# A change to a kernel

A Trainium2 kernel in raw Bass. Each change is traced through the code before it is run; then its result is given, and at the end why.

## The inputs

The reference program's inputs, by name, type and shape:

~~~text
L0_attn_a_x: float32 [2, 1024, 128]
L0_attn_a_w_qkv: float32 [384, 128]
L0_attn_a_w_proj: float32 [128, 128]
L0_attn_a_b_proj: float32 [128]
L0_attn_a_lambda_q1: float32 [4]
L0_attn_a_lambda_k1: float32 [4]
L0_attn_a_lambda_q2: float32 [4]
L0_attn_a_lambda_k2: float32 [4]
L0_attn_a_sub_norm_w: float32 [8]
L0_attn_b_Wq: float32 [128, 128]
L0_attn_b_Wk: float32 [128, 128]
L0_attn_b_Wv: float32 [128, 128]
L0_attn_b_Wo: float32 [128, 128]
L0_attn_b_bo: float32 [128]
L0_ffn_centroids: float32 [64, 128]
L0_ffn_expert_biases: float32 [64]
L0_ffn_Ws_up: float32 [128, 64]
L0_ffn_Ws_down: float32 [64, 128]
L0_ffn_W_up: float32 [64, 128, 64]
L0_ffn_W_down: float32 [64, 64, 128]
~~~

## The kernel

This version passes the check below. Parts that the changes do not touch are left out, as marked.

~~~python
from contextlib import ExitStack
import numpy as np
import concourse.bass as bass
from concourse import mybir
F32 = mybir.dt.float32
F32R = mybir.dt.float32r
BF16 = mybir.dt.bfloat16
ALU = mybir.AluOpType
ACT = mybir.ActivationFunctionType
AX_X = mybir.AxisListType.X
P = 128
BATCH, SEQ, DIM = 2, 1024, 128
NT = BATCH * SEQ // P
TB = SEQ // P
TOK = BATCH * SEQ
BANK = 512
NCH = TOK // BANK
# ... lines 18 to 22 left out
GPB = SUBS // R
NG = BATCH * GPB
# ... lines 25 to 32 left out
QPG = 2 * TB
NQ = NG * QPG
# ... lines 35 to 37 left out
LOOPS = (NQ - BODY) // BODY
# ... lines 39 to 41 left out
SCALE_B = float(1.0 / np.sqrt(HD_B))
S0 = HEADS_B
S1 = SEQ // S0
# ... lines 45 to 51 stand in the diff
        for key in quad_items(g):
            index[key] = len(index)
    return index
def quad_items(g):
    items = []
    if 0 <= g + LEAD < NQ:
        items.append(("max", g + LEAD, 0))
    if (g + 3) % QPG == 0 and 0 <= (g + 3) // QPG < NG:
        items.append(("shift", (g + 3) // QPG))
    if g >= 10 and (g - 10) % TB == 0 and (g - 10) // TB < 2 * NG:
        items.append(("out", (g - 10) // TB // 2, (g - 10) // TB % 2))
    if 0 <= g + LEAD < NQ:
# ... lines 64 to 66 left out
ITEMS_PER_BODY = 2 * BODY + 2 + 4
def ring_order(names):
    return {n: i for i, n in enumerate(names)}
# ... lines 70 to 118 stand in the diff
SIDE_ITEM = ring_order([st for k in SIDE_STEPS for st in SIDE[k] if st[0] in (
    "heads_T", "proj", "x_T", "affinity", "gate_T", "y_T", "gram", "gram_k", "q_k", "energy", "mix_T", "v_mix",
# ... lines 121 to 126 stand in the diff
                 w_q, w_k, w_v, w_o, b_o, cent, e_bias, ws_up, ws_down, w_up, w_down, out):
    ctx = ExitStack()
    with ctx:
        used = {}
        def sb(name, shape, dt=F32, where=ctx):
            used[where] = used.get(where, 0) + int(np.prod(shape[1:])) * (2 if dt == BF16 else 4)
            return where.enter_context(nc.sbuf_tensor(name, shape, dt))
        def sem(name):
            return ctx.enter_context(nc.semaphore(name))
        X = sb("X", [P, NT, DIM])
        XC = sb("XC", [P, NT, DIM])
# ... lines 138 to 144 stand in the diff
        WSDH = sb("WSDH", [P, DIM], F32R); WSDL = sb("WSDL", [P, DIM], F32R)
        SEL = sb("SEL", [P, PAIRS * P], F32R)
        ident = sb("ident", [P, P]); identb = sb("identb", [P, P], BF16)
        WQKV = sb("WQKV", [P, 3, DIM]); WPRJ = sb("WPRJ", [P, DIM]); CENT = sb("CENT", [E, DIM])
        WT = sb("WT", [P, 4, DIM])
        CT = sb("CT", [P, E]); WVT = sb("WVT", [P, DIM])
        T8 = sb("T8", [P, HD_B]); H16 = sb("H16", [P, HEADS_B])
        BLK = sb("BLK", [P, DIM])
        WB = sb("WB", [P, 4, DIM])
        BPROJ = sb("BPROJ", [P, DIM]); BO = sb("BO", [P, DIM]); EBIAS = sb("EBIAS", [P, E])
# ... lines 155 to 162 stand in the diff
        O = XT[:].rearrange("p (g t v) -> p g t v", g=NG, t=TB)
        kept = used[ctx]
        prep = ExitStack()
        RAWU = sb("RAWU", [P, E * F], where=prep); RAWD = sb("RAWD", [P, PAIRS * DIM], where=prep)
        PARTS = sb("PARTS", [P, 3, 2, TOK], BF16, where=prep)
        R1 = XC[:, 0:2 * BANK // DIM, :].rearrange("p t c -> p (t c)").rearrange("p (j n) -> p j n", j=2)
        SELF = SQ
# ... lines 170 to 173 left out
        PR = sb("PR", [P, PRING, R, BANK], where=attn)
        KB = sb("KB", [P, 2, R, SEQ], BF16, where=attn)
        QB = sb("QB", [P, 2, SEQ], BF16, where=attn)
        VG = sb("VG", [P, 2, TB, 2, STRIP], where=attn)
        OTS = sb("OTS", [P, 2, BANK], where=attn)
        SHP = sb("SHP", [P, 2, 3 * R * TB], BF16, where=attn)
        SHT = sb("SHT", [3 * R * TB, 2, P], BF16, where=attn)
        ZERO = sb("ZERO", [P, R * TB], where=attn)
        front = used[attn]
        QA = sb("QA", [P, 2, R, SEQ], BF16, where=attn)
        KA = sb("KA", [P, 2, SEQ], BF16, where=attn)
# ... lines 185 to 192 stand in the diff
        EN = sb("EN", [P, HEADS_B]); en_m = sb("en_m", [P, 1]); en_s = sb("en_s", [P, 1]); en_r = sb("en_r", [P, 1])
        MIXT = sb("MIXT", [P, DIM]); MIX = sb("MIX", [P, DIM]); VMIX = sb("VMIX", [P, BATCH, DIM])
        VP = sb("VP", [P, BATCH, S0, S1]); RT = sb("RT", [P, BATCH, SEQ])
        sb("gap", [P, (front - (used[ctx] - kept)) // 4])
        XH = sb("XH", [P, TOK], F32R); XL = sb("XL", [P, TOK], F32R)
        CWT = sb("CWT", [P, 2, BANK], F32R)
# ... lines 199 to 205 stand in the diff
        mixed_d = nc.dram_tensor("mixed_d", (BATCH, S0, HEADS_B, HD_B, S1), F32, kind="Internal").ap()
        shift_d = nc.dram_tensor("shift_d", (2, 3, R, SEQ), BF16, kind="Internal").ap()
        ld_x, ld_w, ld_mix, ld_exp, ld_b = (sem(n) for n in ("ld_x", "ld_w", "ld_mix", "ld_exp", "ld_b"))
        ident_ok, identb_ok, const_ok, sel_f, sel_r = (sem(n) for n in ("ident_ok", "identb_ok", "const_ok", "sel_f", "sel_r"))
# ... lines 210 to 216 stand in the diff
        w_hi, w_lo = sem("w_hi"), sem("w_lo")
        xb_ok = sem("xb_ok")
        qa_ld = [sem(f"qa_ld{u}") for u in range(2)]
        kb_ld = [sem(f"kb_ld{u}") for u in range(2)]
        m_full, m_free, s_full, p_ready = (sem(n) for n in ("m_full", "m_free", "s_full", "p_ready"))
# ... lines 222 to 231 stand in the diff
        z_full, silu_ok, c_full, hf_ok = (sem(n) for n in ("z_full", "silu_ok", "c_full", "hf_ok"))
        hh_ok, hl_ok, down_ok = sem("hh_ok"), sem("hl_ok"), sem("down_ok")
        y_evac = sem("y_evac")
        blk_ok, en_in, en_exp, mix_in = (sem(n) for n in ("blk_ok", "en_in", "en_exp", "mix_in"))
        mix_w = [sem(f"mix_w{b}") for b in range(BATCH)]
        mix_r = [sem(f"mix_r{b}") for b in range(BATCH)]
        stored = sem("stored")
        block = ctx.enter_context(nc.Block())
        @block.sync
        def _(sp):
# ... lines 242 to 249 left out
            sp.dma_start(EBIAS[:], e_bias.partition_broadcast(P)).then_inc(ld_mix, 16)
# ... lines 251 to 313 left out
            for b in range(BATCH):
                sp.wait_ge(side_free, SIDE_ITEM["v_all", 2 * b + 1] + 1)
# ... lines 316 to 321 left out
            for c in range(NCH):
                sp.wait_ge(side_free, SIDE_ITEM["y_T", NCH + c] + 1)
# ... lines 324 to 326 left out
        def _(pool):
            nsteps = [0]
            def link(ins):
                nsteps[0] += 1
                ins.then_inc(pool_step, 1)
                pool.wait_ge(pool_step, nsteps[0])
            link(nc.gpsimd.memset(ident[:], 0.0))
            nc.gpsimd.affine_select(out=ident[:], in_=ident[:], compare_op=ALU.not_equal, fill=1.0, base=0,
# ... lines 335 to 344 left out
            pool.wait_ge(ident_ok, 1)
            nc.gpsimd.tensor_copy(identb[:], ident[:]).then_inc(identb_ok, 1)
# ... lines 347 to 352 stand in the diff
            pool.wait_ge(sq_ok, 1)
            pool.wait_ge(ve_ok, 1)
            for h in range(2):
# ... lines 356 to 359 left out
                for base in (0, -E):
                    ins = nc.gpsimd.affine_select(out=sel, in_=sel, compare_op=ALU.not_equal, fill=1.0,
                                                  base=base - h * PAIRS, pattern=[[-2, PAIRS // 2], [-1, 2], [0, F]],
# ... lines 363 to 373 left out
            def values(u, g):
                pool.wait_ge(a_free, A_ITEM["va", NCH - 1] + 1)
                nc.gpsimd.tensor_copy(
                    VG[:, u, :, :, 0:VD],
                    VALL[:, bass.ds(g, 1), :, :].rearrange("p o t (h d) -> p (o t) h d", d=VD)).then_inc(v_cp, 1)
            def shift_parts(i, s):
                pool.wait_ge(m_free, i * ITEMS_PER_BODY + (ITEM["max", QPG * s + QPG - 1, 1] + 1))
                u, w = s % 2, R * TB
                nc.gpsimd.tensor_tensor(SHP[:, u, 0:w], NEGMAX[:, u, :], ZERO[:], op=ALU.add).then_inc(sh_split, 1)
                pool.wait_ge(sh_split, i * 8 + (4 * s + 1))
                nc.gpsimd.tensor_tensor(SHR[:], NEGMAX[:, u, :], SHP[:, u, 0:w], op=ALU.subtract).then_inc(sh_split, 1)
                pool.wait_ge(sh_split, i * 8 + (4 * s + 2))
                nc.gpsimd.tensor_tensor(SHP[:, u, w:2 * w], SHR[:], ZERO[:], op=ALU.add).then_inc(sh_split, 1)
                pool.wait_ge(sh_split, i * 8 + (4 * s + 3))
                nc.gpsimd.tensor_tensor(SHP[:, u, 2 * w:3 * w], SHR[:], SHP[:, u, w:2 * w], op=ALU.subtract).then_inc(sh_split, 1)
# ... lines 389 to 397 left out
            shift_parts(0, NG - 1)
            for where in SIDE_STEPS:
                for stage, arg in SIDE[where]:
# ... lines 401 to 406 stand in the diff
                        pool.wait_ge(rms_step, arg + 1)
                        nc.gpsimd.tensor_tensor(
                            XC[:, arg * TB:(arg + 1) * TB, :].rearrange("p t (g v) -> p t g v", v=2 * VD),
                            heads.rearrange("p g t v -> p t g v"),
                            SUBW[:].rearrange("p j v -> p (j v)").unsqueeze(1).unsqueeze(1).to_broadcast([P, TB, GPB, 2 * VD]),
                            op=ALU.mult).then_inc(heads_ok, 1)
                    elif stage == "x_T" and arg[0] == "f":
# ... lines 414 to 419 stand in the diff
                        nc.gpsimd.tensor_tensor(tiles, tiles, BO[:].unsqueeze(1).to_broadcast([P, 4, DIM]), op=ALU.add).then_inc(x_biased, 1)
        @block.scalar
        def _(act):
            def evac(key, dst, src):
                n = A_ITEM[key]
                act.wait_ge(a_full, n + 1)
                nc.scalar.activation(dst, src(n % 4), ACT.Copy).then_inc(a_free, 1)
# ... lines 427 to 429 left out
            nc.scalar.activation(CT[:], PS[:, n % 4, 0:E], ACT.Copy)
            nc.scalar.activation(WVT[:], PS[:, n % 4, E:E + DIM], ACT.Copy).then_inc(a_free, 1)
            act.wait_ge(lam_in, 1)
# ... lines 433 to 440 stand in the diff
                for j in range(2):
                    n, cols = D_ITEM["qk", j, c], slice(c * BANK, (c + 1) * BANK)
                    act.wait_ge(d_full, n + 1)
                    nc.scalar.activation(PARTS[:, 0, j, cols], PS[:, 4 + n % 4, :], ACT.Copy).then_inc(qk_hi, 1)
                    act.wait_ge(qk_r1, n + 1)
                    nc.scalar.activation(PARTS[:, 1, j, cols], R1[:, n % 2, :], ACT.Copy).then_inc(qk_mid, 1)
# ... lines 447 to 452 left out
            for dst, src in ((WUH, RAWU), (WDH, RAWD), (WSUH, RAWSU), (WSDH, RAWSD)):
                nc.scalar.activation(dst[:], src[:], ACT.Copy).then_inc(w_hi, 1)
            for h in range(2):
                act.wait_ge(sel_f, h + 1)
                half = PAIRS // 2 * P
                nc.scalar.activation(SEL[:, h * half:(h + 1) * half], SELF[:].rearrange("p t c -> p (t c)"), ACT.Copy).then_inc(sel_r, 1)
# ... lines 459 to 461 left out
            def exp_quad(i, s):
# ... lines 463 to 465 left out
                for r in range(R):
# ... lines 467 to 469 left out
                    if r == 1 and s >= 9 and (s - 9) % TB == 0:
                        evac_out(i, s)
            def evac_out(i, s):
                g, half = (s - 9) // QPG, (s - 9) // TB % 2
# ... lines 474 to 477 left out
                nc.scalar.activation(OTS[:, half, :], PS[:, 7, :], ACT.Copy).then_inc(o_evac, 1)
            def side_evac(item, dst, src, func=ACT.Copy):
                act.wait_ge(side_full, SIDE_ITEM[item] + 1)
                nc.scalar.activation(dst, src, func).then_inc(side_free, 1)
            def side(where):
                bank = TAIL_BANK if isinstance(where, int) else SIDE_BANK
                for item in SIDE.get(where, ()):
                    stage, arg = item
                    if stage == "rms_squares":
                        act.wait_ge(o_done, 2 * GPB * (arg + 1) + 1)
                        if arg:
                            act.wait_ge(rms_r_ok, arg)
# ... lines 490 to 504 stand in the diff
                        if arg[0] == "b" or arg[1] >= NCH:
                            act.wait_ge(xl_ok, arg[1] % NCH + 1)
                        if arg[0] == "b":
                            nc.scalar.activation(XT[:, cols], PS[:, bank, :], ACT.Copy).then_inc(side_free, 1)
                        else:
                            nc.scalar.activation(XT[:, cols], PS[:, bank, :], ACT.Copy)
                            nc.scalar.activation(XH[:, cols], PS[:, bank, :], ACT.Copy).then_inc(xh_ok, 1)
                            act.wait_ge(xh_ok, arg[1] + 1)
                            act.sem_inc(side_free, 1)
                    elif stage == "affinity":
                        side_evac(item, AFF, PS[:, bank, 0:4 * E].rearrange("p (t e) -> p t e", e=E))
                        act.wait_ge(side_free, SIDE_ITEM[item] + 1)
                        nc.scalar.activation(EX, AFF, ACT.Sigmoid).then_inc(ex_ok, 1)
                    elif stage == "gate_T":
                        side_evac(item, CWT[:, arg % 2, :], PS[:, bank, :])
                    elif stage == "soft_exp":
                        act.wait_ge(en_in, arg + 1)
                        nc.scalar.activation(EN[:], EN[:], ACT.Exp, scale=SCALE_B).then_inc(en_exp, 1)
                    elif stage == "v_all":
# ... lines 524 to 531 left out
            for s in range(NQ - BODY + HEAD_Q, NQ):
                exp_quad(0, s)
                side(s)
# ... lines 535 to 550 stand in the diff
                    act.wait_ge(z_full, g + 1)
# ... lines 552 to 563 stand in the diff
            chunk_sum(2 * NCH - 1)
            side((2 * NCH, 0))
        @block.vector
        def _(dve):
            nsteps = [0]
            def link(ins):
# ... lines 570 to 580 stand in the diff
                nc.vector.tensor_tensor(XC[:], X[:], ln_m[:].unsqueeze(2).to_broadcast([P, NT, DIM]), op=ALU.subtract).then_inc(xc_ok, 1)
# ... lines 582 to 590 stand in the diff
            dve.wait_ge(ident_ok, 1)
            link(nc.vector.tensor_reduce(T8[:], ident[:].rearrange("p (a d) -> p d a", d=HD_B), axis=AX_X, op=ALU.add))
            link(nc.vector.tensor_reduce(H16[:], ident[:].rearrange("p (a d) -> p a d", d=HD_B), axis=AX_X, op=ALU.add))
            nc.vector.tensor_copy(BLK[:].rearrange("p (a d) -> p a d", d=HD_B),
                                  H16[:].unsqueeze(2).to_broadcast([P, HEADS_B, HD_B])).then_inc(blk_ok, 1)
            dve.wait_ge(ld_mix, 16 * 9)
            for j in range(2):
                link(nc.vector.tensor_tensor(lam_p[:, j, :], LAM[:, 2 * j, :], LAM[:, 2 * j + 1, :], op=ALU.mult))
            nc.vector.tensor_reduce(lam_s[:], lam_p[:], axis=AX_X, op=ALU.add).then_inc(lam_in, 1)
            link(nc.vector.tensor_scalar(SUBW[:], SUBW[:], 1.0 - LAMBDA_INIT, None, ALU.mult))
# ... lines 601 to 603 left out
            link(nc.vector.tensor_tensor(neg_lam[:], lam_e[:, 1:2], lam_e[:, 0:1], op=ALU.subtract))
            link(nc.vector.tensor_scalar(neg_lam[:], neg_lam[:], -LAMBDA_INIT, None, ALU.add))
            for c in range(NCH):
                for j in range(2):
                    n, cols = D_ITEM["qk", j, c], slice(c * BANK, (c + 1) * BANK)
                    dve.wait_ge(qk_hi, n + 1)
                    nc.vector.tensor_tensor(R1[:, n % 2, :], PS[:, 4 + n % 4, :], PARTS[:, 0, j, cols], op=ALU.subtract).then_inc(qk_r1, 1)
                    dve.wait_ge(qk_r1, n + 1)
                    dve.wait_ge(qk_mid, n + 1)
                    nc.vector.tensor_tensor(PARTS[:, 2, j, cols], R1[:, n % 2, :], PARTS[:, 1, j, cols], op=ALU.subtract).then_inc(qk_lo, 1)
                    dve.wait_ge(qk_lo, n + 1)
            for n, (dst, src, hi) in enumerate(((WUL, RAWU, WUH), (WDL, RAWD, WDH), (WSUL, RAWSU, WSUH), (WSDL, RAWSD, WSDH))):
                dve.wait_ge(w_hi, n + 1)
                nc.vector.tensor_tensor(dst[:], src[:], hi[:].bitcast(F32), op=ALU.subtract).then_inc(w_lo, 1)
# ... lines 618 to 620 left out
            def max_quad(i, s):
                at = i * ITEMS_PER_BODY
                for key in quad_items(s):
# ... lines 624 to 632 left out
                    elif key[0] == "shift":
# ... lines 634 to 636 left out
                        nc.vector.tensor_copy(SHT[:, ga % 2, :], PS[0:3 * R * TB, e, 0:P // 2].bitcast(BF16)).then_inc(m_free, 1)
                    else:
# ... lines 639 to 643 left out
                        nc.vector.reciprocal(RD[:], rows[:, :, VD]).then_inc(rd_ok, 1)
                        dve.wait_ge(rd_ok, ob + 1)
                        second = RD[:].rearrange("p (m s) -> p m s", s=2)[:, :, 1]
                        nc.vector.tensor_scalar(second, second, neg_lam[:], None, ALU.mult).then_inc(rd_ok, 1)
                        dve.wait_ge(rd_ok, ob + 2)
                        nc.vector.tensor_tensor(TM[:], rows[:, :, 0:VD], RD[:].unsqueeze(2).to_broadcast([P, 4 * R, VD]),
                                                op=ALU.mult).then_inc(m_free, 1)
# ... lines 651 to 653 left out
                        nc.vector.tensor_tensor(dst.rearrange("p o t (h v) -> p (o t) h v", v=VD),
                                                tm[:, :, :, 0, :], tm[:, :, :, 1, :], op=ALU.add).then_inc(o_done, 1)
            for s in range(-LEAD, HEAD_Q):
                max_quad(0, s)
            with dve.Fori(0, LOOPS) as i:
# ... lines 659 to 686 stand in the diff
                            dve.wait_ge(xb_ok, 1)
                        else:
                            dve.wait_ge(x_biased, arg + 1)
                        nc.vector.tensor_tensor(tiles, tiles, PS[:, bank, :], op=ALU.add).then_inc(side_free, 1)
                    elif stage == "y_T":
                        tiles = X[:, 4 * (arg % NCH):4 * (arg % NCH) + 4, :].rearrange("p t c -> p (t c)")
                        nc.vector.tensor_tensor(tiles, tiles, PS[:, bank, :], op=ALU.add).then_inc(side_free, 1)
                    elif stage == "stats":
                        n, c = LN[arg], chunk_of(arg)
                        before = {"f": ("proj", c) if arg[1] < NCH else ("out_b", c), "b": ("y_T", c)}[arg[0]]
                        dve.wait_ge(side_free, SIDE_ITEM[before] + 1)
# ... lines 698 to 701 left out
                            last = nc.vector.bn_aggr(ln_mv[:, n % 2, t, :], ln_st[:, n % 2, t, :])
                        link(last)
# ... lines 704 to 735 stand in the diff
                        nc.vector.tensor_copy(GK[:, arg, :], PS[:, bank, 0:DIM]).then_inc(side_free, 1)
                    elif stage == "q_k":
                        by_head = "p (h d) -> p h d"
                        link(nc.vector.tensor_tensor(QK[:].rearrange(by_head, d=HD_B), PS[:, bank, 0:DIM].rearrange(by_head, d=HD_B),
                                                     T8[:].unsqueeze(1).to_broadcast([P, HEADS_B, HD_B]), op=ALU.mult))
                        nc.vector.tensor_reduce(QKR[:], QK[:].rearrange(by_head, d=HD_B), axis=AX_X, op=ALU.add).then_inc(side_free, 1)
                    elif stage == "energy":
                        link(nc.vector.tensor_reduce(en_m[:], PS[:, bank, 0:HEADS_B], axis=AX_X, op=ALU.max))
                        nc.vector.tensor_scalar(EN[:], PS[:, bank, 0:HEADS_B], en_m[:], None, ALU.subtract).then_inc(side_free, 1)
                        dve.wait_ge(side_free, SIDE_ITEM[item] + 1)
                        dve.sem_inc(en_in, 1)
                    elif stage == "soft_mix":
                        dve.wait_ge(en_exp, arg + 1)
                        link(nc.vector.tensor_reduce(en_s[:], EN[:], axis=AX_X, op=ALU.add))
                        link(nc.vector.reciprocal(en_r[:], en_s[:]))
                        link(nc.vector.tensor_scalar(EN[:], EN[:], en_r[:], None, ALU.mult))
                        nc.vector.tensor_tensor(MIXT[:].rearrange("p (h d) -> p h d", d=HD_B),
                                                EN[:].unsqueeze(2).to_broadcast([P, HEADS_B, HD_B]),
                                                T8[:].unsqueeze(1).to_broadcast([P, HEADS_B, HD_B]), op=ALU.mult).then_inc(mix_in, 1)
                    elif stage == "mix_T":
                        nc.vector.tensor_copy(MIX[:], PS[:, bank, 0:DIM]).then_inc(side_free, 1)
                    elif stage == "v_mix":
                        nc.vector.tensor_copy(VMIX[:, arg, :], PS[:, bank, 0:DIM]).then_inc(side_free, 1)
            for s in range(NQ - BODY + HEAD_Q, NQ + 4):
                max_quad(0, s)
                side(s)
            dve.wait_ge(o_done, 2 * NG + 1)
            for n in range(2 * NCH):
                for j in range(UNITS):
                    g, h = n * UNITS + j, n * PAIRS + j
# ... lines 766 to 775 stand in the diff
                    side((n, j))
            low(2 * NCH * UNITS - 1)
            side((2 * NCH, 0))
        @block.tensor
        def _(pe):
            mm = nc.tensor.matmul
# ... lines 782 to 786 left out
            def transposes(tiles):
                def put(n):
                    for j, t in enumerate(tiles):
                        last = nc.tensor.transpose(PS[:, n, j * P:j * P + t.shape[0]], t, ident[0:t.shape[0], 0:t.shape[0]])
# ... lines 791 to 796 left out
            def centroids(n):
                nc.tensor.transpose(PS[:, n, 0:E], CENT[:], ident[0:E, 0:E])
                return nc.tensor.transpose(PS[:, n, E:E + DIM], WB[:, 2, :], ident[:])
            ring("centT", A_ITEM, a_full, a_free, centroids)
            for c in range(NCH):
                pe.wait_ge(xn_ok, c + 1)
                ring(("xT", c), A_ITEM, a_full, a_free, transposes([XC[:, 4 * c + j, :] for j in range(4)]))
            def chunk(w, c):
                return lambda n: mm(PS[:, n, :], w, XT[:, c * BANK:(c + 1) * BANK], start=True, stop=True)
# ... lines 806 to 857 left out
            def weighted_values(i, s):
# ... lines 859 to 861 left out
                if q == 0:
                    pe.wait_ge(v_cp, i * 2 + s // QPG + 1)
                if mt == 0 and s:
                    pe.wait_ge(o_evac, i * 4 + s // TB)
# ... lines 866 to 880 left out
            def side(where):
                bank = TAIL_BANK if isinstance(where, int) else SIDE_BANK
                for item in SIDE.get(where, ()):
# ... lines 884 to 886 left out
                    if SIDE_ITEM[item]:
                        pe.wait_ge(side_free, SIDE_ITEM[item])
                    else:
                        pe.wait_ge(m_free, ITEM["max", NQ - 1, 1] + 1)
                    if stage == "heads_T":
                        pe.wait_ge(heads_ok, arg // 2 + 1)
# ... lines 893 to 895 left out
                    elif stage == "x_T":
                        c = chunk_of(arg)
                        pe.wait_ge(ln_xn, LN[arg] + 1)
# ... lines 899 to 903 left out
                    elif stage == "gate_T":
                        pe.wait_ge(ch_ok, arg + 1)
                        last = transposes([CH[:, j, :] for j in range(4)])(bank)
                    elif stage == "y_T":
                        pe.wait_ge(y_evac, arg + 1)
# ... lines 909 to 923 left out
                    elif stage == "v_mix":
                        last = mm(PS[:, bank, 0:DIM], WVT[:], MIX[:], start=True, stop=True)
                    elif stage == "v_all":
                        last = chunk(VMIX[:, arg // 2, :], arg)(bank)
                    elif stage == "out_b":
# ... lines 929 to 941 left out
            for s in range(NQ - BODY + HEAD_Q, NQ):
# ... lines 943 to 945 left out
            weighted_values(0, NQ - 1)
            for s in range(NQ, NQ + 4):
                quad(0, s, False)
            def split3(dst, ah, al, bh, bl, first, last):
                mm(dst, ah, bh, start=first, stop=False)
                mm(dst, ah, bl, start=False, stop=False)
                return mm(dst, al, bh, start=False, stop=last)
            def up(n, j):
                g, h, cols = n * UNITS + j, n * PAIRS + j, slice(n % NCH * BANK, (n % NCH + 1) * BANK)
                wh, wl = (WUH[:, j * P:(j + 1) * P], WUL[:, j * P:(j + 1) * P]) if j < PAIRS else (WSUH[:], WSUL[:])
                if g >= 3:
# ... lines 957 to 973 stand in the diff
                pe.wait_ge(xl_ok, n + 1)
                pe.wait_ge(side_free, SIDE_ITEM["gate_T", n] + 1)
# ... lines 976 to 983 stand in the diff
_INS = ["L0_attn_a_x", "L0_attn_a_w_qkv", "L0_attn_a_w_proj", "L0_attn_a_b_proj", "L0_attn_a_lambda_q1",
        "L0_attn_a_lambda_k1", "L0_attn_a_lambda_q2", "L0_attn_a_lambda_k2", "L0_attn_a_sub_norm_w",
# ... lines 986 to 988 left out
def kernel(**inputs):
# ... lines 990 to 995 left out
    for name in _INS:
        a = _np.ascontiguousarray(inputs[name])
        arrays[f"in_{name}_dram"] = a
        args.append(nc.dram_tensor(f"in_{name}_dram", a.shape, _mybir.dt.from_np(a.dtype), kind="ExternalInput").ap())
    for i, (shape, dtype) in enumerate(_OUTS):
        dt = _mybir.dt.from_np(_np.dtype(dtype))
        args.append(nc.dram_tensor(f"out_{i}_dram", shape, dt, kind="ExternalOutput").ap())
# ... lines 1003 to 1005 left out
~~~

## The check

Each version is built for the chip and then run in the instruction-level simulator with its race detector on. The run must end, and the outputs must be finite and agree with the reference within bounds. A version can fail by a data race, a semaphore race, a deadlock, NaN or inf, wrong values, a read of memory that it has not written, or a refusal by the build. The simulator fills memory that was never written with NaN and refuses most reads of bytes that still belong to an earlier tile.

## Change 1, to the kernel above

~~~diff
--- before.py
+++ after.py
@@ -45,7 +45,8 @@
 E, F, TOPK = 64, 64, 8
 PAIRS = E // 2
 UNITS = PAIRS + 1
-LAG = 3
+LAG = 4
+HPLACES = LAG + 1
 def max_pass_items():
     index = {}
     for g in range(-LEAD, NQ + 4):
@@ -70,49 +71,48 @@
 A_ITEM = ring_order(["wT", "centT"] + [("xT", c) for c in range(NCH)] + [("va", c) for c in range(NCH)])
 D_ITEM = ring_order([("qk", j, c) for c in range(NCH) for j in range(2)])
 SIDE = {
-    NQ - 19: [("rms_squares", 0)], NQ - 18: [("rms_sums", 0), ("rms_root", 0), ("rms_scale", 0)],
-    NQ - 14: [("heads_T", 0)], NQ - 13: [("proj", 0), ("stats", ("f", 0))],
-    NQ - 12: [("root", ("f", 0)), ("norm", ("f", 0))], NQ - 10: [("x_T", ("f", 0))],
-    NQ - 8: [("affinity", 0), ("top", 0)], NQ - 6: [("gate", 0)], NQ - 3: [("gate_T", 0)],
-    (0, 2): [("rms_squares", 1)], (0, 3): [("heads_T", 1), ("rms_sums", 1)], (0, 4): [("rms_root", 1)],
-    (0, 5): [("proj", 1), ("stats", ("f", 1))], (0, 6): [("root", ("f", 1)), ("rms_scale", 1)],
-    (0, 8): [("norm", ("f", 1))], (0, 11): [("x_T", ("f", 1))], (0, 14): [("affinity", 1)], (0, 15): [("top", 1)],
-    (0, 18): [("gate", 1)], (0, 23): [("gate_T", 1)],
+    NQ - 19: [("rms_squares", 0)], NQ - 18: [("rms_scale", 0)],
+    NQ - 14: [("heads_T", 0)], NQ - 13: [("proj", 0), ("stats", ("f", 0)), ("norm", ("f", 0))],
+    NQ - 11: [("x_T", ("f", 0))], NQ - 9: [("affinity", 0), ("top", 0)], NQ - 8: [("sum", 0)], NQ - 5: [("gate_T", 0)],
+    (0, 3): [("rms_squares", 1)], (0, 4): [("heads_T", 1), ("rms_scale", 1)],
+    (0, 6): [("proj", 1)], (0, 7): [("stats", ("f", 1))],
+    (0, 9): [("norm", ("f", 1))], (0, 12): [("x_T", ("f", 1))], (0, 15): [("affinity", 1)], (0, 17): [("top", 1)],
+    (0, 20): [("sum", 1)], (0, 24): [("gate_T", 1)],
 }
 for n in (1, 2, 4):
-    c = n - 1
     SIDE.update({
         (n, 1): [("heads_T", n + 1)] if n < NCH else [],
         (n, 3): [("proj", n + 1)] if n < NCH else [],
         (n, 4): [("stats", ("f", n + 1))],
-        (n, 6): [("y_T", n - 1)],
-        (n, 8): [("stats", ("b", c))],
-        (n, 9): [("root", ("f", n + 1)), ("root", ("b", c))],
-        (n, 10): [("norm", ("f", n + 1))], (n, 11): [("norm", ("b", c))],
-        (n, 13): [("x_T", ("f", n + 1))], (n, 15): [("x_T", ("b", c))],
-        (n, 17): [("affinity", n + 1)], (n, 18): [("top", n + 1)], (n, 20): [("gate", n + 1)],
-        (n, 25): [("gate_T", n + 1)],
+        (n, 6): [("norm", ("f", n + 1))],
+        (n, 8): [("y_T", n - 1)],
+        (n, 9): [("stats", ("b", n - 1))],
+        (n, 10): [("x_T", ("f", n + 1))],
+        (n, 11): [("norm", ("b", n - 1))],
+        (n, 13): [("affinity", n + 1)], (n, 15): [("x_T", ("b", n - 1)), ("top", n + 1)],
+        (n, 18): [("sum", n + 1)], (n, 22): [("gate_T", n + 1)],
     })
 for n, b in ((2, 0), (4, 1)):
     SIDE.update({
-        (n, 19): [("gram", b)], (n, 21): [("gram_k", b)], (n, 23): [("q_k", b)], (n, 26): [("energy", b)],
-        (n, 27): [("soft_exp", b)], (n, 28): [("soft_mix", b)],
-        (n, 30): [("mix_T", b)], (n, 32): [("v_mix", b)],
-        (n + 1, 2): [("v_all", 2 * b)], (n + 1, 3): [("v_all", 2 * b + 1)],
-        (n + 1, 6): [("y_T", n)],
-        (n + 1, 11): [("out_b", 2 * b)], (n + 1, 12): [("out_b", 2 * b + 1), ("stats", ("f", 2 * b + NCH))],
-        (n + 1, 13): ([("stats", ("b", 2))] if b == 0 else []),
-        (n + 1, 14): [("root", ("f", 2 * b + NCH))] + ([("root", ("b", 2))] if b == 0 else []),
-        (n + 1, 15): [("norm", ("f", 2 * b + NCH))], (n + 1, 16): ([("norm", ("b", 2))] if b == 0 else []),
-        (n + 1, 17): [("x_T", ("f", 2 * b + NCH))], (n + 1, 19): ([("x_T", ("b", 2))] if b == 0 else []),
-        (n + 1, 20): [("affinity", 2 * b + NCH)], (n + 1, 21): [("top", 2 * b + NCH)],
-        (n + 1, 22): [("gate", 2 * b + NCH)], (n + 1, 27): [("gate_T", 2 * b + NCH)],
+        (n, 17): [("gram", b)], (n, 19): [("gram_k", b)], (n, 21): [("q_k", b)], (n, 24): [("energy", b)],
+        (n, 25): [("soft_exp", b)], (n, 26): [("soft_mix", b)],
+        (n, 28): [("mix_T", b)], (n, 30): [("v_mix", b)],
+        (n + 1, 0): [("v_all", 2 * b)], (n + 1, 1): [("v_all", 2 * b + 1)],
+        (n + 1, 7): [("y_T", n)],
+        (n + 1, 10): [("out_b", 2 * b)], (n + 1, 11): [("stats", ("f", 2 * b + NCH))],
+        (n + 1, 12): [("out_b", 2 * b + 1)],
+        (n + 1, 13): [("norm", ("f", 2 * b + NCH))],
+        (n + 1, 15): [("x_T", ("f", 2 * b + NCH))] + ([("stats", ("b", 2))] if b == 0 else []),
+        (n + 1, 17): [("norm", ("b", 2))] if b == 0 else [],
+        (n + 1, 18): [("affinity", 2 * b + NCH)],
+        (n + 1, 20): [("top", 2 * b + NCH)] + ([("x_T", ("b", 2))] if b == 0 else []),
+        (n + 1, 22): [("sum", 2 * b + NCH)], (n + 1, 26): [("gate_T", 2 * b + NCH)],
     })
 SIDE.update({
-    (6, 1): [("stats", ("f", 7))], (6, 2): [("root", ("f", 7))], (6, 3): [("norm", ("f", 7))],
-    (6, 5): [("x_T", ("f", 7))], (6, 6): [("y_T", 5)],
-    (6, 9): [("affinity", 7)], (6, 10): [("top", 7)], (6, 14): [("gate", 7)], (6, 20): [("gate_T", 7)],
-    (7, 6): [("y_T", 6)],
+    (6, 1): [("stats", ("f", 7))], (6, 3): [("norm", ("f", 7))],
+    (6, 6): [("x_T", ("f", 7))], (6, 8): [("y_T", 5)],
+    (6, 10): [("affinity", 7)], (6, 12): [("top", 7)], (6, 15): [("sum", 7)], (6, 20): [("gate_T", 7)],
+    (7, 8): [("y_T", 6)],
     (8, 0): [("y_T", 7)],
 })
 SIDE_STEPS = sorted([k for k in SIDE if isinstance(k, int)]) + sorted([k for k in SIDE if not isinstance(k, int)])
@@ -121,6 +121,7 @@
     "v_all", "out_b")])
 LN = ring_order([st[1] for k in SIDE_STEPS for st in SIDE[k] if st[0] == "stats"])
 TAIL_BANK, SIDE_BANK = 1, 7
+DOWN_BANK = 6
 def chunk_of(key):
     return key[1] % NCH
 def hybrid_layer(nc, x, w_qkv, w_proj, b_proj, lam_q1, lam_k1, lam_q2, lam_k2, sub_w,
@@ -138,7 +139,7 @@
         SQ = sb("SQ", [P, NT, DIM])
         XT = sb("XT", [P, TOK])
         ln_s = sb("ln_s", [P, NT]); ln_m = sb("ln_m", [P, NT]); ln_v = sb("ln_v", [P, NT])
-        ln_sd = sb("ln_sd", [P, NT]); ln_r = sb("ln_r", [P, NT]); ln_t = sb("ln_t", [P, NT])
+        ln_r = sb("ln_r", [P, NT]); ln_t = sb("ln_t", [P, NT])
         WUH = sb("WUH", [P, E * F], F32R); WUL = sb("WUL", [P, E * F], F32R)
         WDH = sb("WDH", [P, PAIRS * DIM], F32R); WDL = sb("WDL", [P, PAIRS * DIM], F32R)
         WSUH = sb("WSUH", [P, P], F32R); WSUL = sb("WSUL", [P, P], F32R)
@@ -155,8 +156,9 @@
         SUBW = sb("SUBW", [P, 2, VD])
         LAM = sb("LAM", [P, 4, HD_A]); lam_p = sb("lam_p", [P, 2, HD_A]); lam_s = sb("lam_s", [P, 2])
         ln_st = sb("ln_st", [P, 2, 4, 6]); ln_mv = sb("ln_mv", [P, 2, 4, 2]); ln_ve = sb("ln_ve", [P, 2, 4])
-        ln_root = sb("ln_root", [P, 2, 4]); ln_inv = sb("ln_inv", [P, 2, 4]); ln_tmp = sb("ln_tmp", [P, 2, 4])
+        ln_inv = sb("ln_inv", [P, 2, 4]); ln_tmp = sb("ln_tmp", [P, 2, 4])
         rms_r = sb("rms_r", [P, TB * GPB * 2])
+        POWER = sb("POWER", [P, 1])
         top8 = sb("top8", [P, 4, TOPK]); wsum = sb("wsum", [P, 4]); wrec = sb("wrec", [P, 4])
         lam_e = sb("lam_e", [P, 2]); neg_lam = sb("neg_lam", [P, 1])
         VALL = XC[:].rearrange("p t c -> p (t c)").rearrange("p (g t v) -> p g t v", g=NG, t=TB)
@@ -185,8 +187,8 @@
         NEGMAX = sb("NEGMAX", [P, 2, R * TB], where=attn); SHR = sb("SHR", [P, R * TB], where=attn)
         RD = sb("RD", [P, 4 * R], where=attn); TM = sb("TM", [P, 4 * R, VD], where=attn)
         attn.close()
-        SI = sb("SI", [P, 3, BANK]); HF = sb("HF", [P, 3, BANK])
-        HH = sb("HH", [P, 3, BANK], F32R); HL = sb("HL", [P, 3, BANK], F32R)
+        SI = sb("SI", [P, 3, BANK]); HF = sb("HF", [P, HPLACES, BANK])
+        HH = sb("HH", [P, HPLACES, BANK], F32R); HL = sb("HL", [P, HPLACES, BANK], F32R)
         YS = sb("YS", [P, BANK])
         GRAM = sb("GRAM", [P, BATCH, DIM]); GK = sb("GK", [P, BATCH, DIM])
         QK = sb("QK", [P, DIM]); QKR = sb("QKR", [P, HEADS_B])
@@ -199,7 +201,7 @@
         HSQ, CH = SQ[:, 0:TB, :], SQ[:, TB:TB + 4, :]
         AFF, BI, EX, BR = (SQ[:, j:j + 2, :].rearrange("p t c -> p (t c)").rearrange("p (t e) -> p t e", e=E)
                            for j in (TB + 4, TB + 6, 0, 2))
-        rms_s, rms_sd, rms_t = (SQ[:, TB + 4 + j, :] for j in range(3))
+        rms_s, rms_t = (SQ[:, TB + 4 + j, :] for j in range(2))
         PS = ctx.enter_context(nc.psum_tensor("PS", [P, 8, BANK], F32))
         q_stack = nc.dram_tensor("q_stack", (NG, R, STRIP, SEQ), BF16, kind="Internal").ap()
         k_stack = nc.dram_tensor("k_stack", (NG, R, STRIP, SEQ), BF16, kind="Internal").ap()
@@ -210,7 +212,8 @@
         a_full, a_free, d_full, d_free = (sem(n) for n in ("a_full", "a_free", "d_full", "d_free"))
         dve_step = sem("dve_step")
         pool_step = sem("pool_step")
-        xc_ok, sq_ok, ve_ok, sd_ok, xn_ok = (sem(n) for n in ("xc_ok", "sq_ok", "ve_ok", "sd_ok", "xn_ok"))
+        xc_ok, sq_ok, ve_ok, xn_ok = (sem(n) for n in ("xc_ok", "sq_ok", "ve_ok", "xn_ok"))
+        lnr_ok = sem("lnr_ok")
         lam_in, lam_exp = sem("lam_in"), sem("lam_exp")
         qk_hi, qk_r1, qk_mid, qk_lo = (sem(n) for n in ("qk_hi", "qk_r1", "qk_mid", "qk_lo"))
         st_w = [sem(f"st_w{b}") for b in range(BATCH)]
@@ -222,10 +225,11 @@
         av_done, o_evac, o_done, v_cp = (sem(n) for n in ("av_done", "o_evac", "o_done", "v_cp"))
         rd_ok, zeroed = sem("rd_ok"), sem("zeroed")
         sh_split, sh_w, sh_r = sem("sh_split"), sem("sh_w"), sem("sh_r")
-        rms_sq, rms_var, rms_sd_ok, rms_r_ok, rms_step, heads_ok = (
-            sem(n) for n in ("rms_sq", "rms_var", "rms_sd_ok", "rms_r_ok", "rms_step", "heads_ok"))
+        rms_sq, rms_var, rms_r_ok, rms_step, heads_ok = (
+            sem(n) for n in ("rms_sq", "rms_var", "rms_r_ok", "rms_step", "heads_ok"))
         side_full, side_free = sem("side_full"), sem("side_free")
-        ln_var, ln_std, ln_xn = sem("ln_var"), sem("ln_std"), sem("ln_xn")
+        ln_var, ln_r_ok, ln_xn = sem("ln_var"), sem("ln_r_ok"), sem("ln_xn")
+        bi_ok, top_ok, picked, wrec_ok, route_step = (sem(n) for n in ("bi_ok", "top_ok", "picked", "wrec_ok", "route_step"))
         x_biased = sem("x_biased")
         xh_ok, xl_ok = sem("xh_ok"), sem("xl_ok")
         ex_ok, ch_ok = sem("ex_ok"), sem("ch_ok")
@@ -347,6 +351,15 @@
             nc.gpsimd.memset(ZEROS[:], 0.0).then_inc(const_ok, 1)
             nc.gpsimd.memset(ONES[:], 1.0).then_inc(const_ok, 1)
             nc.gpsimd.memset(QA[:].bitcast(F32), 0.0).then_inc(zeroed, 1)
+            def root_inverse(r, t, v, done):
+                link(nc.gpsimd.tensor_tensor(r, v, POWER[:].to_broadcast(list(v.shape)), op=ALU.pow))
+                link(nc.gpsimd.tensor_tensor(t, r, r, op=ALU.mult))
+                link(nc.gpsimd.tensor_tensor(t, t, v, op=ALU.mult))
+                link(nc.gpsimd.tensor_scalar(t, t, -0.5, 1.5, ALU.mult, ALU.add))
+                nc.gpsimd.tensor_tensor(r, r, t, op=ALU.mult).then_inc(done, 1)
+            link(nc.gpsimd.memset(POWER[:], -0.5))
+            pool.wait_ge(ve_ok, 1)
+            root_inverse(ln_r[:], ln_t[:], ln_v[:], lnr_ok)
             pool.wait_ge(ld_mix, 16 * 9)
             pool.wait_ge(xc_ok, 1)
             nc.gpsimd.tensor_tensor(X[:], X[:], BPROJ[:].unsqueeze(1).to_broadcast([P, NT, DIM]), op=ALU.add).then_inc(xb_ok, 1)
@@ -401,6 +414,9 @@
                     if stage == "rms_scale":
                         heads = O[:, arg * GPB:(arg + 1) * GPB, :, :]
                         flat = heads.rearrange("p g t (h v) -> p (g t h) v", v=VD)
+                        pool.wait_ge(rms_var, arg + 1)
+                        root_inverse(rms_r[:], rms_t, rms_s, rms_r_ok)
+                        pool.wait_ge(v_cp, NG)
                         pool.wait_ge(rms_r_ok, arg + 1)
                         nc.gpsimd.tensor_tensor(flat, flat, rms_r[:].unsqueeze(2).to_broadcast([P, TB * GPB * 2, VD]),
                                                 op=ALU.mult).then_inc(rms_step, 1)
@@ -414,6 +430,24 @@
                         cols = slice(chunk_of(arg) * BANK, (chunk_of(arg) + 1) * BANK)
                         pool.wait_ge(xh_ok, arg[1] + 1)
                         nc.gpsimd.tensor_tensor(XL[:, cols], XT[:, cols], XH[:, cols].bitcast(F32), op=ALU.subtract).then_inc(xl_ok, 1)
+                    elif stage == "stats":
+                        n = LN[arg]
+                        pool.wait_ge(ln_var, n + 1)
+                        root_inverse(ln_inv[:, n % 2, :], ln_tmp[:, n % 2, :], ln_ve[:, n % 2, :], ln_r_ok)
+                    elif stage == "affinity":
+                        pool.wait_ge(side_free, SIDE_ITEM["affinity", arg] + 1)
+                        nc.gpsimd.tensor_tensor(BI, AFF, EBIAS[:].unsqueeze(1).to_broadcast([P, 4, E]), op=ALU.add).then_inc(bi_ok, 1)
+                    elif stage == "top":
+                        pool.wait_ge(top_ok, arg + 1)
+                        pool.wait_ge(ex_ok, arg + 1)
+                        nc.gpsimd.tensor_tensor(EX, EX, BR, op=ALU.mult).then_inc(picked, 1)
+                    elif stage == "sum":
+                        pool.wait_ge(wrec_ok, arg + 1)
+                        nc.gpsimd.tensor_tensor(EX, EX, wrec[:].unsqueeze(2).to_broadcast([P, 4, E]), op=ALU.mult).then_inc(route_step, 1)
+                        pool.wait_ge(route_step, 2 * arg + 1)
+                        nc.gpsimd.tensor_copy(CH[:, :, 0:E].bitcast(F32R), EX).then_inc(route_step, 1)
+                        pool.wait_ge(route_step, 2 * arg + 2)
+                        nc.gpsimd.tensor_tensor(CH[:, :, E:2 * E], EX, CH[:, :, 0:E], op=ALU.subtract).then_inc(ch_ok, 1)
                     elif stage == "x_T":
                         tiles = X[:, 4 * arg[1]:4 * arg[1] + 4, :]
                         pool.wait_ge(ln_xn, LN[arg] + 1)
@@ -433,8 +467,6 @@
             nc.scalar.activation(lam_e[:], lam_s[:], ACT.Exp).then_inc(lam_exp, 1)
             act.wait_ge(xc_ok, 1)
             nc.scalar.activation(SQ[:], XC[:], ACT.Square).then_inc(sq_ok, 1)
-            act.wait_ge(ve_ok, 1)
-            nc.scalar.activation(ln_sd[:], ln_v[:], ACT.Sqrt).then_inc(sd_ok, 1)
             for c in range(NCH):
                 evac(("xT", c), XT[:, c * BANK:(c + 1) * BANK], lambda n: PS[:, n, :])
             for c in range(NCH):
@@ -490,15 +522,8 @@
                         nc.scalar.activation(HSQ.rearrange("p t c -> p (t c)"),
                                              O[:, arg * GPB:(arg + 1) * GPB, :, :].rearrange("p g t v -> p (g t v)"),
                                              ACT.Square).then_inc(rms_sq, 1)
-                    elif stage == "rms_root":
-                        act.wait_ge(rms_var, arg + 1)
-                        nc.scalar.activation(rms_sd, rms_s, ACT.Sqrt).then_inc(rms_sd_ok, 1)
                     elif stage == "heads_T":
                         side_evac(item, XT[:, arg * BANK:(arg + 1) * BANK], PS[:, bank, :])
-                    elif stage == "root":
-                        n = LN[arg]
-                        act.wait_ge(ln_var, n + 1)
-                        nc.scalar.activation(ln_root[:, n % 2, :], ln_ve[:, n % 2, :], ACT.Sqrt).then_inc(ln_std, 1)
                     elif stage == "x_T":
                         cols = slice(chunk_of(arg) * BANK, (chunk_of(arg) + 1) * BANK)
                         act.wait_ge(side_full, SIDE_ITEM[item] + 1)
@@ -535,16 +560,16 @@
             evac_out(0, NQ + 1)
             def high(g):
                 n, j = divmod(g, UNITS)
-                if g >= 3:
-                    act.wait_ge(down_ok, g - 2)
+                if g >= HPLACES:
+                    act.wait_ge(down_ok, g - HPLACES + 1)
                 if j < PAIRS:
                     act.wait_ge(hf_ok, n * PAIRS + j + 1)
                 else:
                     act.wait_ge(silu_ok, g + 1)
-                nc.scalar.activation(HH[:, j % 3, :], HF[:, j % 3, :], ACT.Copy).then_inc(hh_ok, 1)
+                nc.scalar.activation(HH[:, g % HPLACES, :], HF[:, g % HPLACES, :], ACT.Copy).then_inc(hh_ok, 1)
             def chunk_sum(n):
                 act.wait_ge(down_ok, (n + 1) * UNITS)
-                nc.scalar.activation(YS[:], PS[:, 5 + n % 2, :], ACT.Copy).then_inc(y_evac, 1)
+                nc.scalar.activation(YS[:], PS[:, DOWN_BANK, :], ACT.Copy).then_inc(y_evac, 1)
             for n in range(2 * NCH):
                 for j in range(UNITS):
                     g = n * UNITS + j
@@ -552,12 +577,12 @@
                     if j < PAIRS and g >= 3 and j != 2:
                         act.wait_ge(hf_ok, n * PAIRS + j - 2 if j >= 3 else (n - 1) * PAIRS + 31 + j)
                     if j == PAIRS:
-                        act.wait_ge(hl_ok, g - 2)
-                        act.wait_ge(hh_ok, g - 2)
-                    nc.scalar.activation((SI if j < PAIRS else HF)[:, j % 3, :], PS[:, j % 3, :], ACT.Silu).then_inc(silu_ok, 1)
+                        act.wait_ge(hl_ok, g - HPLACES + 1)
+                        act.wait_ge(hh_ok, g - HPLACES + 1)
+                    nc.scalar.activation(SI[:, j % 3, :] if j < PAIRS else HF[:, g % HPLACES, :], PS[:, j % 3, :], ACT.Silu).then_inc(silu_ok, 1)
                     if g:
                         high(g - 1)
-                    if n and j == 4:
+                    if n and j == LAG:
                         chunk_sum(n - 1)
                     side((n, j))
             high(2 * NCH * UNITS - 1)
@@ -570,11 +595,6 @@
                 nsteps[0] += 1
                 ins.then_inc(dve_step, 1)
                 dve.wait_ge(dve_step, nsteps[0])
-            def newton(r, t, v):
-                link(nc.vector.tensor_tensor(t, r, r, op=ALU.mult))
-                link(nc.vector.tensor_tensor(t, t, v, op=ALU.mult))
-                link(nc.vector.tensor_scalar(t, t, -0.5, 1.5, ALU.mult, ALU.add))
-                link(nc.vector.tensor_tensor(r, r, t, op=ALU.mult))
             def layernorm():
                 link(nc.vector.tensor_reduce(ln_s[:], X[:], axis=AX_X, op=ALU.add))
                 link(nc.vector.tensor_scalar(ln_m[:], ln_s[:], 1.0 / DIM, None, ALU.mult))
@@ -582,9 +602,7 @@
                 dve.wait_ge(sq_ok, 1)
                 link(nc.vector.tensor_reduce(ln_s[:], SQ[:], axis=AX_X, op=ALU.add))
                 nc.vector.tensor_scalar(ln_v[:], ln_s[:], 1.0 / DIM, LN_EPS, ALU.mult, ALU.add).then_inc(ve_ok, 1)
-                dve.wait_ge(sd_ok, 1)
-                link(nc.vector.reciprocal(ln_r[:], ln_sd[:]))
-                newton(ln_r[:], ln_t[:], ln_v[:])
+                dve.wait_ge(lnr_ok, 1)
                 for c in range(NCH):
                     t = XC[:, 4 * c:4 * c + 4, :]
                     nc.vector.tensor_tensor(t, t, ln_r[:, 4 * c:4 * c + 4].unsqueeze(2).to_broadcast([P, 4, DIM]), op=ALU.mult).then_inc(xn_ok, 1)
@@ -659,28 +677,22 @@
                 for s in range(HEAD_Q, HEAD_Q + BODY):
                     max_quad(i, s)
             def low(g):
-                if g >= 3:
-                    dve.wait_ge(down_ok, g - 2)
+                if g >= HPLACES:
+                    dve.wait_ge(down_ok, g - HPLACES + 1)
                 dve.wait_ge(hh_ok, g + 1)
-                j = g % UNITS
-                nc.vector.tensor_tensor(HL[:, j % 3, :], HF[:, j % 3, :], HH[:, j % 3, :].bitcast(F32), op=ALU.subtract).then_inc(hl_ok, 1)
+                place = g % HPLACES
+                nc.vector.tensor_tensor(HL[:, place, :], HF[:, place, :], HH[:, place, :].bitcast(F32), op=ALU.subtract).then_inc(hl_ok, 1)
             def side(where):
                 bank = TAIL_BANK if isinstance(where, int) else SIDE_BANK
                 for item in SIDE.get(where, ()):
                     stage, arg = item
                     if item in SIDE_ITEM and stage in ("proj", "out_b", "y_T", "gram", "gram_k", "q_k", "energy", "mix_T", "v_mix"):
                         dve.wait_ge(side_full, SIDE_ITEM[item] + 1)
-                    if stage == "rms_sums":
+                    if stage == "rms_scale":
                         dve.wait_ge(rms_sq, arg + 1)
                         link(nc.vector.tensor_reduce(rms_s, HSQ.rearrange("p t c -> p (t c)").rearrange("p (m v) -> p m v", v=VD),
                                                      axis=AX_X, op=ALU.add))
                         nc.vector.tensor_scalar(rms_s, rms_s, 1.0 / VD, EPS_A, ALU.mult, ALU.add).then_inc(rms_var, 1)
-                    elif stage == "rms_scale":
-                        dve.wait_ge(rms_sd_ok, arg + 1)
-                        link(nc.vector.reciprocal(rms_r[:], rms_sd))
-                        newton(rms_r[:], rms_t, rms_s)
-                        dve.wait_ge(v_cp, NG)
-                        dve.sem_inc(rms_r_ok, 1)
                     elif stage in ("proj", "out_b"):
                         tiles = X[:, 4 * arg:4 * arg + 4, :].rearrange("p t c -> p (t c)")
                         if stage == "proj":
@@ -704,32 +716,24 @@
                         nc.vector.tensor_scalar(ln_ve[:, n % 2, :], ln_mv[:, n % 2, :, 1], LN_EPS, None, ALU.add).then_inc(ln_var, 1)
                     elif stage == "norm":
                         n, c = LN[arg], chunk_of(arg)
-                        dve.wait_ge(ln_std, n + 1)
-                        link(nc.vector.reciprocal(ln_inv[:, n % 2, :], ln_root[:, n % 2, :]))
-                        newton(ln_inv[:, n % 2, :], ln_tmp[:, n % 2, :], ln_ve[:, n % 2, :])
                         for t in range(4):
                             last = nc.vector.tensor_scalar(XC[:, 4 * c + t, :], X[:, 4 * c + t, :], ln_mv[:, n % 2, t, 0:1],
                                                            ln_inv[:, n % 2, t:t + 1], ALU.subtract, ALU.mult)
                         last.then_inc(ln_xn, 1)
                     elif stage == "top":
-                        dve.wait_ge(side_free, SIDE_ITEM["affinity", arg] + 1)
-                        link(nc.vector.tensor_tensor(BI, AFF, EBIAS[:].unsqueeze(1).to_broadcast([P, 4, E]), op=ALU.add))
+                        dve.wait_ge(bi_ok, arg + 1)
                         for t in range(4):
                             last = nc.vector.max(top8[:, t, :], BI[:, t, :])
                         link(last)
                         for t in range(4):
                             last = nc.vector.match_replace(BR[:, t, :], top8[:, t, :], BI[:, t, :], -3.0e38)
                         link(last)
-                        link(nc.vector.tensor_tensor(BR, BR, BI, op=ALU.not_equal))
-                    elif stage == "gate":
-                        dve.wait_ge(ex_ok, arg + 1)
-                        link(nc.vector.tensor_tensor(EX, EX, BR, op=ALU.mult))
+                        nc.vector.tensor_tensor(BR, BR, BI, op=ALU.not_equal).then_inc(top_ok, 1)
+                    elif stage == "sum":
+                        dve.wait_ge(picked, arg + 1)
                         link(nc.vector.tensor_reduce(wsum[:], EX, axis=AX_X, op=ALU.add))
                         link(nc.vector.tensor_scalar(wsum[:], wsum[:], 1e-8, None, ALU.add))
-                        link(nc.vector.reciprocal(wrec[:], wsum[:]))
-                        link(nc.vector.tensor_tensor(EX, EX, wrec[:].unsqueeze(2).to_broadcast([P, 4, E]), op=ALU.mult))
-                        link(nc.vector.tensor_copy(CH[:, :, 0:E].bitcast(F32R), EX))
-                        nc.vector.tensor_tensor(CH[:, :, E:2 * E], EX, CH[:, :, 0:E], op=ALU.subtract).then_inc(ch_ok, 1)
+                        nc.vector.reciprocal(wrec[:], wsum[:]).then_inc(wrec_ok, 1)
                     elif stage == "gram":
                         nc.vector.tensor_copy(GRAM[:, arg, :], PS[:, bank, 0:DIM]).then_inc(side_free, 1)
                     elif stage == "gram_k":
@@ -766,10 +770,10 @@
                     if j < PAIRS:
                         dve.wait_ge(silu_ok, g + 1)
                         dve.wait_ge(c_full, h + 1)
-                        if g >= 3:
-                            dve.wait_ge(hh_ok, g - 2)
-                            dve.wait_ge(hl_ok, g - 2)
-                        nc.vector.tensor_tensor(HF[:, j % 3, :], SI[:, j % 3, :], PS[:, 3 + j % 2, :], op=ALU.mult).then_inc(hf_ok, 1)
+                        if g >= HPLACES:
+                            dve.wait_ge(hh_ok, g - HPLACES + 1)
+                            dve.wait_ge(hl_ok, g - HPLACES + 1)
+                        nc.vector.tensor_tensor(HF[:, g % HPLACES, :], SI[:, j % 3, :], PS[:, 3 + h % 3, :], op=ALU.mult).then_inc(hf_ok, 1)
                     if g:
                         dve.wait_ge(hf_ok, n * PAIRS + j if j <= PAIRS else n * PAIRS)
                         low(g - 1)
@@ -957,17 +961,17 @@
                     pe.wait_ge(silu_ok, g - 2)
                 split3(PS[:, j % 3, :], wh, wl, XH[:, cols], XL[:, cols], True, True).then_inc(z_full, 1)
                 if j < PAIRS:
-                    if h >= 2:
-                        pe.wait_ge(hf_ok, h - 1)
-                    mm(PS[:, 3 + j % 2, :], SEL[:, j * P:(j + 1) * P], CWT[:, n % 2, :], start=True, stop=True).then_inc(c_full, 1)
+                    if h >= 3:
+                        pe.wait_ge(hf_ok, h - 2)
+                    mm(PS[:, 3 + h % 3, :], SEL[:, j * P:(j + 1) * P], CWT[:, n % 2, :], start=True, stop=True).then_inc(c_full, 1)
             def down(g):
                 n, j = divmod(g, UNITS)
                 wh, wl = (WDH[:, j * DIM:(j + 1) * DIM], WDL[:, j * DIM:(j + 1) * DIM]) if j < PAIRS else (WSDH[:], WSDL[:])
-                if j == 0 and n >= 2:
-                    pe.wait_ge(y_evac, n - 1)
+                if j == 0 and n:
+                    pe.wait_ge(y_evac, n)
                 pe.wait_ge(hh_ok, g + 1)
                 pe.wait_ge(hl_ok, g + 1)
-                split3(PS[:, 5 + n % 2, :], wh, wl, HH[:, j % 3, :], HL[:, j % 3, :], j == 0, j == UNITS - 1).then_inc(down_ok, 1)
+                split3(PS[:, DOWN_BANK, :], wh, wl, HH[:, g % HPLACES, :], HL[:, g % HPLACES, :], j == 0, j == UNITS - 1).then_inc(down_ok, 1)
             pe.wait_ge(m_free, len(ITEM))
             pe.wait_ge(o_evac, 2 * NG)
             for n in range(2 * NCH):
@@ -976,8 +980,9 @@
                 for j in range(UNITS):
                     up(n, j)
                     side((n, j))
-                    if n * UNITS + j >= LAG:
-                        down(n * UNITS + j - LAG)
+                    for g in ([n * UNITS + j - LAG] if j > LAG + 1 or (n and j < LAG) else
+                              [n * UNITS, n * UNITS + 1] if j == LAG + 1 else []):
+                        down(g)
             for g in range(2 * NCH * UNITS - LAG, 2 * NCH * UNITS):
                 down(g)
             side((2 * NCH, 0))
~~~

### Trace

1. Hunks in order.
- Constants: `LAG` 3 to 4, new `HPLACES` = 5.
- `SIDE`: stages `rms_sums`, `rms_root`, `root` and `gate` go, `sum` arrives, steps move.
- `DOWN_BANK = 6`.
- Buffers: `ln_sd`, `ln_root`, `rms_sd` go; `POWER` arrives; `HF`, `HH`, `HL` grow to 5 places.
- Semaphores: `sd_ok`, `rms_sd_ok`, `ln_std` go; `lnr_ok`, `ln_r_ok`, `bi_ok`, `top_ok`, `picked`, `wrec_ok`, `route_step` arrive.
- GpSimd: `root_inverse`, and branches for `rms_scale`, `stats`, `affinity`, `top`, `sum`.
- ScalarE: three Sqrt activations go; `high`, `chunk_sum` and the Silu indexing change.
- VectorE: `newton` and the three reciprocals before it go; `low`, `norm`, `top`, `sum` and the HF product change.
- TensorE: gate product in banks 3 to 5 (`3 + h % 3`), down sum in bank 6, new down schedule.

2. `SIDE.update` replaces lists under equal keys; does any key collide? The first loop uses second indices 1, 3, 4, 6, 8, 9, 10, 11, 13, 15, 18, 22 for n = 1, 2, 4. The second adds 17, 19, 21, 24, 25, 26, 28, 30 at n = 2, 4, and separate keys at 3 and 5. Nothing is overwritten. `y_T` appears for 0 to 7 and `gate_T` for 0 to 7, each before its chunk: `gate_T` 4 at (3, 26), 6 at (5, 26), 7 at (6, 20). Closed.

3. Down schedule, `LAG` = 4, 33 units. For n = 0, j = 0 to 4 issues nothing; j = 5 issues g = 0 and 1; j = 6 issues 2; j = 32 issues 28. For n = 1, j = 0 to 3 issues 29 to 32, j = 4 nothing, j = 5 issues 33 and 34. The final loop issues 260 to 263. Each unit appears once, in order.

4. Can the single down bank 6 be overwritten before it is read, or deadlock? `chunk_sum(n - 1)` runs at ScalarE's (n, 4) after `down_ok` reaches 33n. That count comes from TensorE's (n, 3). The first down of chunk n, at (n, 5), waits `pe.wait_ge(y_evac, n)`. ScalarE's (n, 4) needs only `z_full` from `up(n, 4)`, which TensorE issues earlier. No cycle. `y_T` n-1 at (n, 8), or n-1 at (n, 7), needs `y_evac` n, already produced by then. Closed.

5. Five places of `HF`, `HH`, `HL`. For g = 5, place 0: the HF product waits `hh_ok` 1 and `hl_ok` 1, so both readers of unit 0 are done. `high(5)` and `low(5)` wait `down_ok` 1, so `down(0)` has read. For the shared unit g = 32, Silu waits `hl_ok` 28 and `hh_ok` 28, covering unit 27, place 2, the same place. In progress terms, ScalarE's (1, 6) runs `high(38)` and waits `down_ok` 34, which is `down(33)` issued at TensorE's (1, 5). That suffices; no hang.

6. Gate banks. h = 3 uses bank 3 again and waits `hf_ok` 1, the product of h = 0. VectorE reads `3 + h % 3` after `c_full` h + 1. At n = 1, j = 0, h = 32 gives bank 5, which the down sum no longer uses. z keeps banks 0 to 2, side 7. Closed.

7. The first layernorm. The removed wait `dve.wait_ge(sd_ok, 1)` becomes `dve.wait_ge(lnr_ok, 1)`. GpSimd waits `ve_ok` 1 before reading `ln_v`, and the last product of `root_inverse` increments `lnr_ok`. The steps inside are separated by `link`, which waits on `pool_step`; the Trainium skill's GPSIMD page warns that consecutive Pool instructions are no barrier between cores, and these waits satisfy that. `POWER` is written and linked before use. Operands are all in SBUF, legal for GpSimd. Closed.

8. `rms_scale`. VectorE writes `rms_s` and increments `rms_var`; GpSimd waits `rms_var` arg + 1, runs the root, and waits `rms_r_ok` arg + 1 before scaling. ScalarE's wait `act.wait_ge(rms_r_ok, arg)` remains met. `rms_s` and `rms_t` share bytes with `AFF`; GpSimd's read of `AFF` for chunk 0 increments `bi_ok`, which VectorE waits for in `top` before it reaches `rms_scale` 1 at (0, 4). Closed.

9. Routing. `affinity`: GpSimd waits `side_free`, writes `BI`, increments `bi_ok`. `top`: VectorE waits `bi_ok`, fills `BR`, increments `top_ok`; GpSimd waits `top_ok` and `ex_ok` and increments `picked`. `sum`: VectorE waits `picked`, increments `wrec_ok`; GpSimd waits it, and `route_step` counts 2·arg + 1 and 2·arg + 2 separate its copy and subtract. `ch_ok` then releases `gate_T`. Every handover has a pair.

10. The removed `root` and the changed `norm`. Previously VectorE waited `dve.wait_ge(ln_std, n + 1)`, then wrote `ln_inv` itself under `link`. Now GpSimd writes it:
`pool.wait_ge(ln_var, n + 1)`
`root_inverse(ln_inv[:, n % 2, :], ln_tmp[:, n % 2, :], ln_ve[:, n % 2, :], ln_r_ok)`.
What orders VectorE's read? In `norm` the remaining code goes from `n, c = LN[arg], chunk_of(arg)` straight to the loop with `nc.vector.tensor_scalar(XC[:, 4 * c + t, :], X[:, 4 * c + t, :], ln_mv[:, n % 2, t, 0:1], ln_inv[:, n % 2, t:t + 1], ...)`. No line there waits on `ln_r_ok`.

11. Could another VectorE wait cover it? The general wait at the top of `side` applies to `proj`, `out_b`, `y_T` and others, not `norm`. `ln_r_ok` is a new name; among the printed lines it occurs only at its creation and in `root_inverse`'s increment, and the omitted lines are unchanged from the version that had no such name. For the first trip, step NQ - 13 holds `proj` 0, `stats` ("f", 0), `norm` ("f", 0) in direct succession. `stats` ends with the `ln_var` increment; the next VectorE instruction in `side` is the read of `ln_inv[:, 0, 0:1]`. GpSimd only begins its five linked operations once `ln_var` is 1.

12. A middle trip: `stats` ("f", 2) at (1, 4), `norm` at (1, 6). VectorE's waits between, on `silu_ok`, `c_full`, `hh_ok`, `hl_ok`, `hf_ok`, come from ScalarE, TensorE and itself; none follows GpSimd's root for that n. Elapsed time may make the value right, but no order exists. Its own queue cannot order VectorE against GpSimd; the Trainium skill's architecture page says engines synchronise only through semaphores.

13. What the first read would contain: `ln_inv` is written by `root_inverse` alone, so at NQ - 13 it may still hold the NaN fill. That could also surface as NaN downstream, but the unordered write and read of `ln_inv` are the cause, and the race detector is on.

14. Weighing: the pipeline, banks, schedule and routing handovers close. The missing wait in `norm` is present on every schedule, first met at ("f", 0). The forecast is a data race on `ln_inv` between GpSimd's write and VectorE's read; NaN is the secondary possibility.

Verdict before the run: it fails with a data race (chance of passing: 3 in 100).

### Result

The version read memory that it had not written, or went out of bounds.

~~~text
RuntimeError: Attempt to read data for sbuf tensor ln_inv (id: 46) accessed memory that's uninitialized
~~~

## Trying a fix

Steps 10 and 11 found this fault: the message's `ln_inv`, still unwritten, is what VectorE's first `norm` reads before GpSimd's `root_inverse` fills it. The repair must supply the unused `ln_r_ok` wait; the other new semaphores each have a printed wait.

~~~diff
--- before.py
+++ after.py
@@ -717,4 +717,5 @@
                     elif stage == "norm":
                         n, c = LN[arg], chunk_of(arg)
+                        dve.wait_ge(ln_r_ok, n + 1)
                         for t in range(4):
                             last = nc.vector.tensor_scalar(XC[:, 4 * c + t, :], X[:, 4 * c + t, :], ln_mv[:, n % 2, t, 0:1],
~~~

GpSimd takes the `stats` items in `LN` order and adds one to `ln_r_ok` after each last product, so `n + 1` names the right root. Reuse two norms later is held by `ln_var`, issued after the earlier norm's reads. GpSimd's earlier side items need only earlier steps, so no wait cycle appears. The remaining risk is a second fault in the moved routing or down schedule, which the early stop hid. Chance of passing: 86 in 100.

The patched version passed the check.

The passing run confirms that the printed wait completes the handover and that no second fault stopped this version; the patched version was not run on a chip. It cures the fault, with one wait per norm and no part of the change given up. What VectorE loses is running ahead of GpSimd's root, an overlap that was never legal. The moved schedule passed only as part of the whole.

## Why change 1 failed

The rule that decides comes from the check: bytes may not be read before they are written. Behind it stands the Trainium skill's architecture overview, by which engines run in parallel and synchronise only through semaphores. Before the change VectorE wrote the scales itself, under `link`, after waiting on `ln_std`. A chip could give wrong results as well, since `norm` could use stale or unfinished scales.

The trace in hindsight. Steps 10 to 12 found the missing wait. Step 14 chose the wrong class: it forecast a data race, ranked NaN second and did not name the unwritten read at all.

Step 13 reached the deciding fact, "`ln_inv` is written by `root_inverse` alone", then expected the fill to surface as NaN downstream or the race detector to speak first. The printed check lists "a read of memory that it has not written" as its own failure. At `NQ - 13` the read directly follows the increment that starts a five-operation chain, so the first access is most likely a read of bytes never written; the message gives no trip.

Step 12 leaves `down_ok` out of its list of VectorE's waits, although `low` waits for it. TensorE increments it, and the counts waited for there do not follow GpSimd's root for that trip either, so the conclusion stands.

Step 8 justified the `rms_s` and `AFF` sharing by GpSimd's `bi_ok`; that covers GpSimd's read of `AFF` only. ScalarE's Sigmoid read is covered by `ex_ok`, which GpSimd waits for before it increments `picked`, and VectorE waits for `picked` in `sum` 0.

Step 4 says that ScalarE's (n, 4) "needs only `z_full`"; before `chunk_sum` it also waits for `hf_ok` and, in `high`, for `down_ok`, but these are met by work that TensorE issues before (n, 5), so the conclusion stands. The patched version showed no second fault.

To carry over. When a producer moves to another engine and its old wait is deleted, find a wait of the consumer that orders its read after the new producer's last write, on the new completion semaphore or through a chain of other waits. If there is none, check whether the first read can precede the first write ever, because the check may then report an unwritten read instead of a data race.
